# A change to a kernel

A Trainium2 kernel in Tile for eight cores. Each change is traced through the code before it is run; then its result is given, and at the end why.

## The inputs

From the reference program:

~~~python
kernel_name = 'mk_recurrent_d1_jaxref_r8_d90832'
~~~

The reference program's inputs, by name, type and shape, before any split over the cores:

~~~text
L0_attn_hidden_states: bfloat16 [8, 512, 128]
L0_attn_Wq: bfloat16 [128, 128]
L0_attn_bq: bfloat16 [128]
L0_attn_Wk: bfloat16 [128, 128]
L0_attn_bk: bfloat16 [128]
L0_attn_Wv: bfloat16 [128, 128]
L0_attn_bv: bfloat16 [128]
L0_attn_Wo: bfloat16 [384, 128]
L0_attn_bo: bfloat16 [128]
L0_attn_Wg: bfloat16 [128, 3]
L0_attn_bg: bfloat16 [3]
L0_attn_Wc: bfloat16 [512, 128]
L0_attn_bc: bfloat16 [128]
L0_attn_Ws: bfloat16 [128, 1]
L0_attn_bs: bfloat16 [1]
L0_ffn_Wq: bfloat16 [1024, 128]
L0_ffn_keys: bfloat16 [8, 32, 2, 64]
L0_ffn_W_down: bfloat16 [8192, 128]
L0_ffn_W_up: bfloat16 [8192, 128]
~~~

## The kernel

This version passes the check below. Lines that stand in the diff are not repeated here, as marked.

~~~python
import numpy as np
# ... lines 2 to 8 stand in the diff
    logical_to_physical_core_id,
)
F = mybir.dt.float32
B = mybir.dt.bfloat16
H = mybir.dt.float16
A = mybir.AluOpType
AF = mybir.ActivationFunctionType
X = mybir.AxisListType.X
SCALE = float(1.0 / np.sqrt(8.0))
# ... lines 18 to 23 stand in the diff
    rows = [(2, 2), (2, 3), (2, 4), None, None, None, (4, 2), (3, 2), (3, 3)]
    rows += [(0, j) for j in range(16)]
    rows += [(i, 0) for i in range(1, 16)] + [None]
    rows += [(1, j) for j in range(1, 8)] + [None] * 3 + [(i, 1) for i in range(7, 1, -1)]
    assert len(rows) == NE
    return rows
def constants():
    tri = (np.arange(128)[:, None] < np.arange(128)[None, :]).astype(np.float16)
    iota = np.broadcast_to(np.arange(1, 65, dtype=np.float16), (128, 64))
    sel = np.zeros((256, NE), np.float16)
    for e, ij in enumerate(candidates()):
        if ij is not None:
            sel[ij[0] * 16 + ij[1], e] = 1.0
    sel = sel.reshape(2, 128, NE).transpose(1, 0, 2).reshape(128, 2 * NE)
    return np.concatenate([tri, iota, sel], axis=1)
def window_mask():
    w = np.arange(4)[:, None]
    q = np.arange(128)[None, :]
    k = np.arange(80)[None, :]
    ind = (q // 32 == w).astype(np.float32)
    msk = np.where((k >= 16 * w) & (k < 16 * w + 32), 0.0, -1.0e30).astype(np.float32)
    return np.concatenate([ind, msk], axis=1)
def kernel(tc, ins, outs):
    nc = tc.nc
    out = outs[0]
    x = ins["L0_attn_hidden_states"]
    g = lambda n: ins["L0_attn_" + n]
    wdn, wup, wqf, keys = (ins["L0_ffn_" + n] for n in ("W_down", "W_up", "Wq", "keys"))
    ctab = constants()
    NCST = ctab.shape[1]
    cst = nc.inline_tensor(ctab, name="cst")
# ... lines 55 to 61 stand in the diff
        def T(name, shape, dt):
# ... lines 63 to 68 stand in the diff
            out=xs[:].rearrange("p (a b) d -> p a (b d)", a=2),
            in_=x[0].rearrange("(a p b) d -> p a (b d)", a=2, b=2),
        )
        keyn = T("keyn", [128, 2, 128], B)
        nc.sync.dma_start(
            out=keyn[:], in_=keys[:, :, :, :].rearrange("(a h) k p d -> (h k) a (p d)", a=2)
        )
        wqr = T("wqr", [64, 8, 2, 128], B)
        wq_v = wqf[:, :].rearrange("(p h e s) k -> p e h (s k)", p=2, h=8, s=2)
        for p in range(2):
            nc.sync.dma_start(
                out=wqr[32 * p : 32 * p + 32].rearrange("e h s k -> e h (s k)"), in_=wq_v[p]
            )
        cs = T("cs", [128, NCST], H)
        nc.sync.dma_start(out=cs[:], in_=cst[:, :])
        wa = T("wa", [128, 3, 128], B)
        for i, n in enumerate(("Wq", "Wk", "Wv")):
            nc.sync.dma_start(out=wa[:, i, :], in_=g(n)[:, :])
        wdr = T("wdr", [128, 2, 128], B)
        nc.sync.dma_start(out=wdr[:], in_=wdn[0:256, :].rearrange("(c r) d -> r c d", c=2))
        wur = T("wur", [128, 2, 128], B)
        nc.sync.dma_start(out=wur[:], in_=wup[0:256, :].rearrange("(c r) d -> r c d", c=2))
        wo = T("wo", [128, 3, 128], B)
        nc.sync.dma_start(out=wo[:], in_=g("Wo")[:, :].rearrange("(c d) k -> d c k", c=3))
        wc = T("wc", [128, 4, 128], B)
        nc.sync.dma_start(out=wc[:], in_=g("Wc")[:, :].rearrange("(c d) k -> d c k", c=4))
# ... lines 95 to 118 stand in the diff
        mv = T("mv", [128, 4, 2], F)
        lv = T("lv", [128, 4], F)
# ... lines 121 to 136 stand in the diff
            for b in range(2):
                mm(xt_ps[:, b, :], xnh[:, 2 * a + b, :], idh, start=True, stop=True)
# ... lines 139 to 184 stand in the diff
                mm(
                    s_ps[:].rearrange("q k p h -> q (k p h)"),
                    xtile(c),
                    mh[:].rearrange("q k p h -> q (k p h)"),
# ... lines 189 to 198 stand in the diff
        nc.gpsimd.memset(ws2[:, 1:2], 1.0)
        wmb = T("wmb", [4, 208], B)
# ... lines 201 to 214 stand in the diff
        sc_ps = bank("sc_ps", [128, 512])
        for c in range(4):
            mm(
                sc_ps[:, 128 * c : 128 * c + 128],
                ncol[:, c : c + 1].to_broadcast([128, 128]),
                idf[:],
                start=True,
                stop=True,
            )
        lg = T("lg", [128, 4], F)
# ... lines 225 to 243 stand in the diff
            ioh.unsqueeze(1).to_broadcast([128, 4, 64]),
# ... lines 245 to 346 stand in the diff
        wt = T("wt", [128, 3, 128], B)
        nc.scalar.copy(wt[:], wt_ps[:])
        av_ps = bank("av_ps", [128, 512])
        wo_f = wo[:].rearrange("d c k -> d (c k)")
        mm(av_ps[:, 0:128], wt[:, 0, :], wt[:, 1, :], start=True, stop=True)
        mm(av_ps[:, 128:512], wt[:, 2, :], wo_f, start=True, stop=True)
        av = T("av", [128, 512], H)
        nc.scalar.copy(av[:], av_ps[:])
        qa = av[:, 0:128]
        vo_w = lambda i: av[:, 128 + 128 * i : 256 + 128 * i]
        cb_ps = bank("cb_ps", [128, 512])
        mm(cb_ps[:, 384:385], wt[:, 1, :], bcol[:, 0:1], start=True, stop=True)
        mm(cb_ps[0:1, 0:384], bcol[:, 2:3], wo_f, start=True, stop=True)
        cq = T("cq", [128, 1], F)
        nc.scalar.copy(cq[:], cb_ps[:, 384:385])
        bvo = T("bvo", [1, 384], H)
        nc.scalar.copy(bvo[:], cb_ps[0:1, 0:384])
        g_ps = bank("g_ps", [128, 4, 3])
        for c in range(4):
            mm(g_ps[:, c, :], ones[0:1, :], brow[:, 128:131], start=True, stop=False)
            mm(g_ps[:, c, :], xth[:, 128 * c : 128 * c + 128], wg[:], start=False, stop=True)
# ... lines 368 to 375 stand in the diff
        sm = T("sm", [128, 12], F)
        nc.gpsimd.memset(sm[:], 1.0)
        nc.gpsimd.tensor_scalar(sm[:, 5:9], gsum[:], 1e-6, None, A.add)
        q_ps = bank("q_ps", [128, 512])
        mm(q_ps[:, 0:272], qa, xth[:, 0:272], start=True, stop=True)
        qw = T("qw", [128, 16, 32], H)
        act(qw[:, :, 0:16], q_ps[:, 0:256].rearrange("d (w i) -> d w i", i=16), AF.Identity, bias=cq[:])
        act(qw[:, :, 16:32], q_ps[:, 16:272].rearrange("d (w i) -> d w i", i=16), AF.Identity, bias=cq[:])
        xc_ps = bank("xc_ps", [128, 512])
        for r in range(4):
            mm(
                xc_ps[:, 0:128],
                wc[:, r, :],
                xth[:].rearrange("d (n r) -> d r n", r=4)[:, r, :],
                start=(r == 0),
                stop=(r == 3),
            )
        xc = T("xc", [128, 128], H)
        act(xc[:], xc_ps[:, 0:128], AF.Identity, bias=bcf[:])
# ... lines 395 to 429 stand in the diff
        mm(vc_ps[:], ones[0:1, :], bvo[:, 0:128], start=True, stop=False)
# ... lines 431 to 441 stand in the diff
        ptt(fac[:, 4:5], rc[:, 4:5], gn[:, 0:1], A.mult)
        for i, (lo, n) in enumerate(cuts):
            act(pg[:, lo : lo + n], pr[:, lo : lo + n], AF.Identity, scale=fac[:, i : i + 1])
        pt_ps = bank("pt_ps", [128, 640], H)
        for i in range(4):
            nc.tensor.transpose(pt_ps[0:80, 128 * i : 128 * i + 128], pg[:, 80 * i : 80 * i + 80], idh)
        nc.tensor.transpose(pt_ps[:, 512:640], pg[:, 320:448], idh)
        pt = T("pt", [128, 704], H)
        nc.scalar.copy(pt[0:80, 0:512], pt_ps[0:80, 0:512])
        nc.scalar.copy(pt[:, 512:640], pt_ps[:, 512:640])
        xq_ps = bank("xq_ps", [128, 512])
        for c in range(4):
            mm(xq_ps[:, 0:64], xnh[:, c, :], sel[:, c, :], start=(c == 0), stop=(c == 3))
        xq = T("xq", [128, 64], H)
        nc.scalar.copy(xq[:], xq_ps[:, 0:64])
        mm(xq_ps[:, 64:128], qa, xq[:], start=True, stop=True)
        qs = T("qs", [128, 64], H)
        act(qs[:], xq_ps[:, 64:128], AF.Identity, bias=cq[:])
        mm(xq_ps[0:64, 128:192], qs[:], xq[:], start=True, stop=True)
        mm(xq_ps[0:64, 256:384], ones[0:1, 0:64], bvo[:, 128:256], start=True, stop=False)
# ... lines 462 to 474 stand in the diff
        nc.tensor.transpose(ps2[:], pg[0:64, 448:512], idh[0:64, 0:64])
        nc.scalar.copy(pt[0:64, 640:704], ps2[:])
        y_t = [bank(f"y_ps{a}", [128, 2, 128]) for a in range(2)]
        even = lambda lo, n, rows: pt[0:rows, lo : lo + n].rearrange("k (p b) -> k b p", b=2)
        for c in (2, 3, 0, 1):
            a, b = c // 2, c % 2
            o = y_t[a][:, b, :]
            if b == 0:
                bo2 = brow[:, 0:128].unsqueeze(1).to_broadcast([1, 2, 128])
                mm(y_t[a][:], ones[0:1, :], bo2, start=True, stop=False, **kw)
            mm(o, xtile(c), idh, start=False, stop=False, **kw)
            for s in range(2):
                gi = 2 * a + s
                mm(
                    y_t[a][64 * s : 64 * s + 64, b, :], even(128 * gi, 128, 80)[:, b, :], vw[:, gi, :],
                    start=False, stop=(s == 1 and c == 3), **kw,
                )
            if a == 0:
                mm(y_t[a][0:64, b, :], even(512, 128, 128)[:, b, :], vc[:], start=False, stop=False, **kw)
        for b in range(2):
            mm(y_t[0][0:32, b, :], even(640, 64, 64)[:, b, :], vs[:], start=False, stop=(b == 1), **kw)
        s1 = T("s1", [128, 4], F)
        s2 = T("s2", [128, 4], F)
        rs2 = T("rs2", [128, 4], F)
        nb2 = T("nb2", [128, 4], F)
        var2 = T("var2", [128, 4], F)
        sh = T("sh", [128, 4, 128], H)
        pts = nc.gpsimd.tensor_scalar
        for a in (1, 0):
            sl = slice(2 * a, 2 * a + 2)
            for c in (2 * a, 2 * a + 1):
                y = y_t[a][:, c % 2, :]
                act(junk[:, 0:128], y, AF.Identity, accum_out=s1[:, c : c + 1])
                act(junk[:, 128:256], y, AF.Square, accum_out=s2[:, c : c + 1])
            pts(s1[:, sl], s1[:, sl], -1.0 / 128, None, A.mult)
            pts(s2[:, sl], s2[:, sl], 1.0 / 128, 4e-6, A.mult, A.add)
            ptt(var2[:, sl], s1[:, sl], s1[:, sl], A.mult)
            ptt(var2[:, sl], s2[:, sl], var2[:, sl], A.subtract)
            ptt(rs2[:, sl], var2[:, sl], half[:, sl], A.pow)
            ptt(nb2[:, sl], s1[:, sl], rs2[:, sl], A.mult)
            for c in (2 * a, 2 * a + 1):
                act(
# ... lines 517 to 542 stand in the diff
            vtt(at[:], wt_acc[:], gv[:, b : b + n, :], A.mult)
            f_ps = bank(f"f_ps{k}", [128, n, 128])
            for cc in range(n):
# ... lines 546 to 551 stand in the diff
            vtt(res[:], v[:], xs[:, sl, :], A.add)
            return res
        def send(cc, k, c0, n, res):
            sem = cc.sems[k]
            a, b = c0 // 2, c0 % 2
            ov = out[:, 256 * a : 256 * a + 256, :].rearrange("r (p b) d -> p r b d", b=2)[:, :, b : b + n, :]
            for arm in tc.SwitchCoreId([mybir.EngineType.Pool, mybir.EngineType.SP], n=128):
                rank = arm.logical % 8
                first = arm.logical - rank
                phys = [
                    logical_to_physical_core_id(first + r, arm.node_id_4, trn_type="TRN2") for r in range(8)
                ]
                pa = PhysicalAddress.from_phys(phys[0], node_id=arm.node_id_4)
                cc.remote_dma(
                    every[k][:, rank, :, :],
                    res[:],
                    remote_sem=sem,
                    dma_engine_mask=get_dma_mask_from_physical(int(arm) % 128, phys[0]),
                    pid=pa.pnc,
                    routing_id=pa.rid,
                )
                if rank == 0:
                    total = sum(bin(get_dma_mask_from_physical(p, phys[0])).count("1") for p in phys)
                    cc.wait_inc(sem, total, acquire=[every[k][:]])
                    nc.sync.dma_start(
                        out=ov.rearrange("p r b d -> p r (b d)") if n == 2 else ov[:, :, 0, :],
                        in_=every[k][:].rearrange("p r b d -> p r (b d)"),
                    )
# ... lines 580 to 600 stand in the diff
~~~

## The check

Each version is built for the chip and then run in the instruction-level simulator with its race detector on. The run must end, and the outputs must be finite and agree with the reference within bounds. A version can fail by a data race, a semaphore race, a deadlock, NaN or inf, wrong values, a read of memory that it has not written, or a refusal by the build. The simulator fills memory that was never written with NaN and refuses most reads of bytes that still belong to an earlier tile. Tile gives a tile its slot at its first write; tiles of one tag take their slots in the order in which the code first writes them, while other ready work may be reordered; a deadlock over slots is found when the kernel is built. The race detector takes semaphore waits and drains, with what follows from them, as order. Queue order serves between TensorE's matmuls and transposes, except in the row-tile case below; on another engine it does not order a compute instruction's write after an earlier compute instruction's read, whatever the distance. It also counts as data races, when nothing orders them, two engines on one PSUM bank and 32-partition quadrant, reads included; two matmuls from different row tiles of one tiling mode into one bank and quadrant; and two Pool instructions in which different Q7 cores both read or both write the same 16 partitions, the cores being counted from each operand's start partition. A wait on an engine's compute instruction covers its earlier compute instructions. Most reads of SBUF or PSUM bytes last written under another tensor's name are refused, padding included.

## Change 1, to the kernel above

~~~diff
--- before.py
+++ after.py
@@ -2,7 +2,6 @@
 import concourse.bass as bass
 import concourse.tile as tile
 from concourse import mybir
-from concourse.masks import make_identity
 from concourse.libnrt import (
     PhysicalAddress,
     get_dma_mask_from_physical,
@@ -18,6 +17,7 @@
 PAD = -60000.0
 NE = 57
 E0, A0, B0, V0, U0, NR = 32, 41, 57, 73, 89, 105
+FILL = [4, 14, 2, 2, 4, 10, 8, 10, 4, 20, 12]
 def input_shard_spec():
     return {"L0_attn_hidden_states": (("core_a", "core_b", "hbm"), None, None)}
 def candidates():
@@ -55,7 +55,11 @@
     wmk = nc.inline_tensor(window_mask(), name="wmk")
     mm = nc.tensor.matmul
     act = nc.scalar.activation
-    vtt = nc.vector.tensor_tensor
+    class Pinned:
+        def __getattr__(self, name):
+            return lambda *a, **k: tc.keep_in_program_order(getattr(nc.vector, name)(*a, **k))
+    V = Pinned()
+    vtt = V.tensor_tensor
     with tc.tile_pool(name="sb", bufs=1) as sb, tc.tile_pool(
         name="ps", bufs=8, space=bass.MemoryType.PSUM
     ) as psp:
@@ -63,6 +67,7 @@
             return sb.tile(shape, dt, name=name)
         def bank(name, shape, dt=F):
             return psp.tile(shape, dt, name=name, tag="bank")
+        kw = dict(skip_group_check=True)
         nc.scalar.preload_act_table_set("natural_log_exp_and_others")
         xs = T("xs", [128, 4, 128], B)
         nc.sync.dma_start(
@@ -95,24 +100,32 @@
         wm = T("wm", [4, 208], F)
         nc.sync.dma_start(out=wm[:], in_=wmk[:, :])
         epsc = T("epsc", [128, 1], F)
-        nc.vector.memset(epsc[:], 1e-5)
+        V.memset(epsc[:], 1e-5)
         ones = T("ones", [128, 128], H)
-        nc.vector.memset(ones[:], 1.0)
+        V.memset(ones[:], 1.0)
         idt = T("idt", [128, 128], H)
-        make_identity(nc, idt[:])
+        V.memset(idt[:], 0.0)
+        pin = tc.keep_in_program_order
+        one = nc.gpsimd.to_reg(1.0)
+        pin(
+            nc.gpsimd.affine_select(
+                out=idt[:], in_=idt[:], compare_op=A.not_equal, fill=one, base=0,
+                pattern=[[-1, 128]], channel_multiplier=1,
+            )
+        )
         idh = idt[:]
         half = T("half", [128, 4], F)
-        nc.vector.memset(half[:], -0.5)
+        V.memset(half[:], -0.5)
         ws2 = T("ws2", [128, 2], B)
-        nc.gpsimd.dma_start(out=ws2[:, 0:1], in_=g("Ws")[:, :])
+        pin(nc.gpsimd.dma_start(out=ws2[:, 0:1], in_=g("Ws")[:, :]))
         bcol = T("bcol", [128, 3], B)
         for i, n in enumerate(("bq", "bc", "bv")):
-            nc.gpsimd.dma_start(out=bcol[:, i : i + 1], in_=g(n)[:].rearrange("(d o) -> d o", o=1))
+            pin(nc.gpsimd.dma_start(out=bcol[:, i : i + 1], in_=g(n)[:].rearrange("(d o) -> d o", o=1)))
         wg = T("wg", [128, 3], B)
-        nc.gpsimd.dma_start(out=wg[:], in_=g("Wg")[:, :])
+        pin(nc.gpsimd.dma_start(out=wg[:], in_=g("Wg")[:, :]))
         brow = T("brow", [1, 132], B)
-        nc.gpsimd.dma_start(out=brow[:, 128:131], in_=g("bg")[:].rearrange("(o d) -> o d", o=1))
-        nc.gpsimd.dma_start(out=brow[:, 0:128], in_=g("bo")[:].rearrange("(o d) -> o d", o=1))
+        pin(nc.gpsimd.dma_start(out=brow[:, 128:131], in_=g("bg")[:].rearrange("(o d) -> o d", o=1)))
+        pin(nc.gpsimd.dma_start(out=brow[:, 0:128], in_=g("bo")[:].rearrange("(o d) -> o d", o=1)))
         trih, ioh = cs[:, 0:128], cs[:, 128:192]
         selm = lambda c: cs[:, 192 + NE * c : 192 + NE * (c + 1)]
         st = T("st", [128, 4, 6], F)
@@ -121,16 +134,25 @@
         rstd = T("rstd", [128, 4], F)
         xnh = T("xnh", [128, 4, 128], H)
         xth = T("xth", [128, 512], H)
-        def ln_half(a):
+        kt = T("kt", [64, 2, 256], B)
+        mh = T("mh", [128, 32, 2, 8], H)
+        xab = [tuple(T(f"x{n}{hf}", [128, 32, 2, 2, 8], H) for n in "ab") for hf in range(2)]
+        S_t = [T(f"S{hf}", [128, NR, 16], H) for hf in range(2)]
+        def xtile(c):
+            a, b = c // 2, c % 2
+            return xth[:, 256 * a : 256 * a + 256].rearrange("d (p b) -> d b p", b=2)[:, b, :]
+        def ln_stats(a):
             for c in (2 * a, 2 * a + 1):
-                nc.vector.bn_stats(st[:, c, :], xs[:, c, :])
+                V.bn_stats(st[:, c, :], xs[:, c, :])
+        def ln_aggr(a):
             for c in (2 * a, 2 * a + 1):
-                nc.vector.bn_aggr(mv[:, c, :], st[:, c, :])
+                V.bn_aggr(mv[:, c, :], st[:, c, :])
             s2 = slice(2 * a, 2 * a + 2)
             act(lv[:, s2], mv[:, s2, 1], AF.Ln, bias=epsc[:])
             act(rstd[:, s2], lv[:, s2], AF.Exp, scale=-0.5)
+        def ln_apply(a):
             for c in (2 * a, 2 * a + 1):
-                nc.vector.tensor_scalar(
+                V.tensor_scalar(
                     xnh[:, c, :], xs[:, c, :], mv[:, c, 0:1], rstd[:, c : c + 1], A.subtract, A.mult
                 )
             xt_ps = bank(f"xt_ps{a}", [128, 2, 128])
@@ -139,46 +161,29 @@
             nc.scalar.copy(
                 xth[:, 256 * a : 256 * a + 256].rearrange("d (p b) -> d b p", b=2), xt_ps[:]
             )
-        def xtile(c):
-            a, b = c // 2, c % 2
-            return xth[:, 256 * a : 256 * a + 256].rearrange("d (p b) -> d b p", b=2)[:, b, :]
-        xr_ps = bank("xr_ps", [128, 4, 128])
-        for c in range(4):
-            mm(xr_ps[:, c, :], xs[:, c, :], idh, start=True, stop=True)
-        xrt = T("xrt", [128, 4, 128], B)
-        nc.scalar.copy(xrt[:], xr_ps[:])
-        kt_ps = bank("kt_ps", [64, 2, 256])
-        for a in range(2):
-            kv = keyn[:, a, :].rearrange("q (e s) -> q s e", s=2)
-            for s in range(2):
-                mm(kt_ps[:, s, 128 * a : 128 * a + 128], kv[:, s, :], idh, start=True, stop=True)
-        kt = T("kt", [64, 2, 256], B)
-        nc.scalar.copy(kt[:], kt_ps[:])
-        mh = T("mh", [128, 32, 2, 8], H)
-        for p in range(2):
-            m_ps = bank(f"m_ps{p}", [128, 8, 32])
-            for h in range(8):
+        def fold_keys():
+            kt_ps = bank("kt_ps", [64, 2, 256])
+            for a in range(2):
+                kv = keyn[:, a, :].rearrange("q (e s) -> q s e", s=2)
                 for s in range(2):
-                    mm(
-                        m_ps[:, h, :],
-                        wqr[32 * p : 32 * p + 32, h, s, :],
-                        kt[32 * p : 32 * p + 32, s, 32 * h : 32 * h + 32],
-                        start=(s == 0),
-                        stop=(s == 1),
-                    )
-            eng = (nc.scalar.copy, nc.vector.tensor_copy)[p]
-            eng(mh[:, :, p, :].rearrange("q k h -> q h k"), m_ps[:])
-        ln_half(0)
-        xab = []
-        S_t = []
-        for hf in range(2):
-            xa = T(f"xa{hf}", [128, 32, 2, 2, 8], H)
-            xb = T(f"xb{hf}", [128, 32, 2, 2, 8], H)
-            xab.append((xa, xb))
-            S = T(f"S{hf}", [128, NR, 16], H)
-            S_t.append(S)
+                    mm(kt_ps[:, s, 128 * a : 128 * a + 128], kv[:, s, :], idh, start=True, stop=True)
+            nc.scalar.copy(kt[:, 0, :], kt_ps[:, 0, :])
+            V.tensor_copy(kt[:, 1, :], kt_ps[:, 1, :])
+        def fold_queries():
+            for p in range(2):
+                m_ps = bank(f"m_ps{p}", [128, 8, 32])
+                for h in range(8):
+                    for s in range(2):
+                        mm(
+                            m_ps[:, h, :],
+                            wqr[32 * p : 32 * p + 32, h, s, :],
+                            kt[32 * p : 32 * p + 32, s, 32 * h : 32 * h + 32],
+                            start=(s == 0),
+                            stop=(s == 1),
+                        )
+                eng = (nc.scalar.copy, V.tensor_copy)[p]
+                eng(mh[:, :, p, :].rearrange("q k h -> q h k"), m_ps[:])
         def sims_half(hf):
-            xa, xb = xab[hf]
             for cc in (1, 0):
                 c = 2 * hf + cc
                 s_ps = bank(f"s_ps{c}", [128, 32, 2, 8])
@@ -189,10 +194,22 @@
                     start=True,
                     stop=True,
                 )
-                evac = nc.vector.tensor_copy if (hf, cc) == (0, 1) else nc.scalar.copy
-                evac(xa[:, :, :, cc, :], s_ps[:])
+                evac = V.tensor_copy if (hf, cc) == (0, 1) else nc.scalar.copy
+                evac(xab[hf][0][:, :, :, cc, :], s_ps[:])
+        ln_stats(0)
+        ln_aggr(0)
+        ln_stats(1)
+        fold_keys()
+        ln_apply(0)
+        ln_aggr(1)
+        fold_queries()
+        ln_apply(1)
         sims_half(0)
-        ln_half(1)
+        xr_ps = bank("xr_ps", [128, 4, 128])
+        for c in range(4):
+            mm(xr_ps[:, c, :], xs[:, c, :], idh, start=True, stop=True)
+        xrt = T("xrt", [128, 4, 128], B)
+        nc.scalar.copy(xrt[:], xr_ps[:])
         sims_half(1)
         idf = T("idf", [128, 128], F)
         nc.gpsimd.tensor_copy(idf[:], idh)
@@ -201,14 +218,157 @@
         nc.gpsimd.tensor_copy(wmb[:], wm[:])
         bcf = T("bcf", [128, 1], F)
         nc.gpsimd.tensor_copy(bcf[:], bcol[:, 1:2])
-        kw = dict(skip_group_check=True)
+        wdu_ps = bank("wdu_ps", [128, 256])
+        for c in range(2):
+            mm(wdu_ps[:, 0:NE], wdr[:, c, :], selm(c), start=(c == 0), stop=(c == 1))
+        for c in range(2):
+            mm(wdu_ps[0:NE, 128:256], selm(c), wur[:, c, :], start=(c == 0), stop=(c == 1))
+        wdt = T("wdt", [128, NE], B)
+        nc.scalar.copy(wdt[:], wdu_ps[:, 0:NE])
+        wu = T("wu", [NE, 128], B)
+        nc.scalar.copy(wu[:], wdu_ps[0:NE, 128:256])
+        ht_ps = bank("ht_ps", [NE, 512])
+        mm(ht_ps[:], wdt[:], xth[:], start=True, stop=True)
+        gt = T("gt", [NE, 512], F)
+        act(gt[:], ht_ps[:], AF.Gelu)
+        for S in S_t:
+            for lo, n in ((35, 3), (72, 1), (80, 3)):
+                nc.gpsimd.memset(S[:, lo : lo + n, :], PAD)
+        def clean(src, dst, n):
+            v = src.rearrange("q (b n) l -> q b n l", n=n)
+            w = dst.rearrange("q (b n) l -> q b n l", n=n)
+            m = n // 2
+            return [
+                lambda: vtt(w[:, :, 0:m, :], v[:, :, 0:m, :], v[:, :, m:n, :], A.max),
+                lambda: vtt(w[:, :, m:n, :], v[:, :, 0:m, :], v[:, :, m:n, :], A.min),
+            ]
+        def odd_even(src, dst, p, k):
+            v = src.rearrange("q (b n) l -> q b n l", n=2 * p)
+            w = dst.rearrange("q (b n) l -> q b n l", n=2 * p)
+            j = 0 if k == p else k
+            def pairs(t, which):
+                t = t[:, :, j : 2 * p - j, :].rearrange("q b (g z) l -> q b g z l", z=2 * k)
+                return t[:, :, :, k * which : k * which + k, :].rearrange("q b g i l -> q b g (i l)")
+            def first():
+                if j:
+                    ends = lambda t: t.rearrange("q b (m j) l -> q b m (j l)", j=j)[:, :, :: 2 * p // j - 1, :]
+                    nc.gpsimd.tensor_copy(ends(w), ends(v))
+                vtt(pairs(w, 0), pairs(v, 0), pairs(v, 1), A.max)
+            return [first, lambda: vtt(pairs(w, 1), pairs(v, 0), pairs(v, 1), A.min)]
+        def sort_steps(hf):
+            cur, nxt = (t[:].rearrange("q k p c h -> q k (p c h)") for t in xab[hf])
+            steps = []
+            for p in (1, 2, 4, 8):
+                k = p
+                while k >= 1:
+                    steps.append(odd_even(cur, nxt, p, k))
+                    cur, nxt = nxt, cur
+                    k //= 2
+            def merge(dst, src):
+                return [lambda: vtt(dst[:, 0:16], src[:, 0:16], src[:, 16:32][:, ::-1, :], A.max)]
+            steps.append(merge(nxt, cur))
+            cur, nxt = nxt, cur
+            for n in (16, 8, 4, 2):
+                steps.append(clean(cur[:, 0:16], nxt[:, 0:16], n))
+                cur, nxt = nxt, cur
+            return steps, cur[:, 0:16]
+        def cand_steps(hf, srt, tt):
+            S = S_t[hf]
+            sx, sy = srt[:, :, 0:16], srt[:, :, 16:32]
+            def bc(ap, n):
+                return ap.to_broadcast([128, n, 16])
+            zy = lambda j, n=1: S[:, A0 + j : A0 + j + n]
+            zx = lambda i, n=1: S[:, B0 - 1 + i : B0 - 1 + i + n]
+            return [
+                lambda: tt(S[:, A0 : A0 + 16], sy, bc(sy[:, 0:1], 16), A.subtract),
+                lambda: tt(S[:, B0 : B0 + 15], sx[:, 1:16], bc(sx[:, 0:1], 15), A.subtract),
+                lambda: tt(S[:, V0 : V0 + 7], zy(1, 7), bc(zx(1), 7), A.add),
+                lambda: tt(S[:, V0 + 10 : V0 + 16], zx(2, 6)[:, ::-1], bc(zy(1), 6), A.add),
+                lambda: tt(S[:, E0 : E0 + 3], zy(2, 3), bc(zx(2), 3), A.add),
+                lambda: tt(S[:, E0 + 6 : E0 + 8], zx(3, 2)[:, ::-1], bc(zy(2), 2), A.add),
+                lambda: tt(S[:, E0 + 8 : E0 + 9], zx(3), zy(3), A.add),
+            ]
+        def threshold_steps(hf):
+            S = S_t[hf]
+            ex = T(f"ex{hf}", [128, NE, 16], H)
+            W1 = T(f"W1{hf}", [128, 40, 16], H)
+            W2 = T(f"W2{hf}", [128, 40, 16], H)
+            K = T(f"K{hf}", [128, 48, 16], H)
+            def first():
+                act(ex[:], S[:, E0 : E0 + NE], AF.Exp)
+                nc.gpsimd.tensor_copy(K[:, 37:38], S[:, E0 + 8 : E0 + 9])
+                vtt(S[:, U0 : U0 + 16], S[:, A0 : A0 + 16], S[:, B0 : B0 + 16][:, ::-1], A.max)
+            steps = [
+                [first],
+                clean(S[:, V0 : V0 + 32], S[:, 0:32], 16),
+                clean(S[:, 0:40], W1[:], 8),
+                clean(W1[:], W2[:], 4),
+                clean(W2[:], W1[:], 2),
+                [lambda: vtt(K[:, 0:16], W1[:, 0:16], W1[:, 16:32][:, ::-1], A.max)],
+                [lambda: vtt(K[:, 16:24], K[:, 0:8], K[:, 8:16], A.min)],
+                clean(K[:, 16:24], K[:, 24:32], 8),
+                clean(K[:, 24:32], K[:, 16:24], 4),
+                clean(K[:, 16:24], K[:, 24:32], 2),
+                [lambda: vtt(K[:, 32:37], K[:, 26:31], W1[:, 32:37][:, ::-1], A.min)],
+                [lambda: vtt(K[:, 38:42], K[:, 31:35], K[:, 34:38], A.max)],
+                [lambda: vtt(K[:, 42:44], K[:, 38:40], K[:, 40:42], A.max)],
+                [lambda: vtt(K[:, 44:45], K[:, 42:43], K[:, 43:44], A.max)],
+            ]
+            mk = T(f"mk{hf}", [128, NE, 16], H)
+            w = T(f"w{hf}", [128, NE, 16], H)
+            wn = T(f"wn{hf}", [128, NE, 16], H)
+            den = T(f"den{hf}", [128, 16], F)
+            rd = T(f"rd{hf}", [128, 1, 16], H)
+            def mask():
+                vtt(mk[:], S[:, E0 : E0 + NE], K[:, 44:45].to_broadcast([128, NE, 16]), A.is_ge)
+            def weigh():
+                vtt(w[:], ex[:], mk[:], A.mult)
+            def total():
+                V.tensor_reduce(den[:], w[:].rearrange("q e l -> q l e"), axis=X, op=A.add)
+            def invert():
+                with nc.allow_low_precision("softmax weights are held in fp16"):
+                    V.reciprocal(rd[:, 0, :], den[:])
+            steps += [[mask], [weigh], [total], [invert]]
+            return steps, wn, lambda l0, n: vtt(
+                wn[:, :, l0 : l0 + n], w[:, :, l0 : l0 + n], rd[:, :, l0 : l0 + n].to_broadcast([128, NE, n]),
+                A.mult,
+            )
+        def flat(steps):
+            return [f for step in steps for f in step]
+        def weave(main, other, every):
+            res, other = [], list(other)
+            for step in main:
+                res += step
+                for _ in range(every):
+                    if other:
+                        res.append(other.pop(0))
+            return res, other
+        sort0, srt0 = sort_steps(0)
+        sort1, srt1 = sort_steps(1)
+        ptt = nc.gpsimd.tensor_tensor
+        thr0, wn0, norm0 = threshold_steps(0)
+        thr1, wn1, norm1 = threshold_steps(1)
+        LAG = 3
+        queue = flat(sort0[:LAG])
+        q, rest = weave(sort0[LAG:], flat(sort1), 2)
+        queue += q
+        queue += [lambda: [f() for f in cand_steps(0, srt0, ptt)]]
+        queue += rest[:-2]
+        q, rest = weave(thr0[:-1], rest[-2:] + cand_steps(1, srt1, vtt) + flat(thr1[:-4]), 2)
+        queue += q + rest
+        queue.reverse()
+        def fill(n):
+            for _ in range(n):
+                if queue:
+                    queue.pop()()
         u_ps = bank("u_ps", [128, 8])
         for c in range(4):
             mm(u_ps[:, c : c + 1], xrt[:, c, :], ws2[:, 0:1], start=True, stop=True)
         mm(u_ps[:, 4:5], ones[:], ws2[:, 0:1], start=True, stop=True)
+        fill(FILL[0])
         ncol = T("ncol", [128, 6], F)
-        nc.vector.tensor_copy(ncol[:, 4:5], u_ps[:, 4:5])
-        nc.vector.scalar_tensor_tensor(
+        V.tensor_copy(ncol[:, 4:5], u_ps[:, 4:5])
+        V.scalar_tensor_tensor(
             ncol[:, 0:4], mv[:, :, 0], ncol[:, 4:5], u_ps[:, 0:4], A.mult, A.subtract
         )
         vtt(ncol[:, 0:4], ncol[:, 0:4], rstd[:], A.mult)
@@ -225,19 +385,22 @@
         junk = T("junk", [128, 512], H)
         for c in range(4):
             act(junk[:], sc_ps[:], AF.Sign, bias=ncol[:, c : c + 1], scale=-1.0, accum_out=lg[:, c : c + 1])
+        fill(FILL[1])
         mt = T("mt", [128, 2, 2], H)
-        nc.vector.tensor_scalar(mt[:].rearrange("p a b -> p (a b)"), lg[:], -384.0, None, A.is_le)
+        V.tensor_scalar(mt[:].rearrange("p a b -> p (a b)"), lg[:], -384.0, None, A.is_le)
         pos_ps = bank("pos_ps", [128, 2, 2])
         mm(pos_ps[:], trih, mt[:, :, 0:1].to_broadcast([128, 2, 2]), start=True, stop=False, **kw)
         mm(pos_ps[:], trih, mt[:, :, 1:2].to_broadcast([128, 2, 2]), start=False, stop=False, **kw)
         for b in range(2):
             mm(pos_ps[:, 1, :], ones[:], mt[:, 0, b : b + 1].to_broadcast([128, 2]), start=False, stop=False, **kw)
         mm(pos_ps[:, :, 1], idh, mt[:, :, 0], start=False, stop=True, **kw)
+        fill(FILL[2])
         pos = T("pos", [128, 4], H)
-        nc.vector.scalar_tensor_tensor(
+        V.scalar_tensor_tensor(
             pos[:], pos_ps[:].rearrange("p a b -> p (a b)"), 1.0, mt[:].rearrange("p a b -> p (a b)"),
             A.add, A.mult,
         )
+        fill(FILL[3])
         sel = T("sel", [128, 4, 64], H)
         vtt(
             sel[:],
@@ -245,102 +408,6 @@
             pos[:].unsqueeze(2).to_broadcast([128, 4, 64]),
             A.is_equal,
         )
-        for S in S_t:
-            for lo, n in ((35, 3), (72, 1), (80, 3)):
-                nc.gpsimd.memset(S[:, lo : lo + n, :], PAD)
-        def mirror(src, dst, n):
-            v = src.rearrange("q (b n) l -> q b n l", n=n)
-            w = dst.rearrange("q (b n) l -> q b n l", n=n)
-            m = n // 2
-            a0, a1 = v[:, :, 0:m, :], v[:, :, m:n, :][:, :, ::-1, :]
-            vtt(w[:, :, 0:m, :], a0, a1, A.max)
-            vtt(w[:, :, m:n, :][:, :, ::-1, :], a0, a1, A.min)
-        def clean(src, dst, n):
-            v = src.rearrange("q (b n) l -> q b n l", n=n)
-            w = dst.rearrange("q (b n) l -> q b n l", n=n)
-            m = n // 2
-            vtt(w[:, :, 0:m, :], v[:, :, 0:m, :], v[:, :, m:n, :], A.max)
-            vtt(w[:, :, m:n, :], v[:, :, 0:m, :], v[:, :, m:n, :], A.min)
-        def sort_half(hf):
-            cur, nxt = (t[:].rearrange("q k p c h -> q k (p c h)") for t in xab[hf])
-            for n in (2, 4, 8, 16):
-                mirror(cur, nxt, n)
-                cur, nxt = nxt, cur
-                k = n // 2
-                while k > 1:
-                    clean(cur, nxt, k)
-                    cur, nxt = nxt, cur
-                    k //= 2
-            vtt(nxt[:, 0:16], cur[:, 0:16], cur[:, 16:32][:, ::-1, :], A.max)
-            cur, nxt = nxt, cur
-            for n in (16, 8, 4, 2):
-                clean(cur[:, 0:16], nxt[:, 0:16], n)
-                cur, nxt = nxt, cur
-            return cur[:, 0:16]
-        def cand_half(hf, srt, eng):
-            S = S_t[hf]
-            tt = eng.tensor_tensor
-            sx, sy = srt[:, :, 0:16], srt[:, :, 16:32]
-            def bc(ap, n):
-                return ap.to_broadcast([128, n, 16])
-            zy = lambda j, n=1: S[:, A0 + j : A0 + j + n]
-            zx = lambda i, n=1: S[:, B0 - 1 + i : B0 - 1 + i + n]
-            tt(S[:, A0 : A0 + 16], sy, bc(sy[:, 0:1], 16), A.subtract)
-            tt(S[:, B0 : B0 + 15], sx[:, 1:16], bc(sx[:, 0:1], 15), A.subtract)
-            tt(S[:, V0 : V0 + 7], zy(1, 7), bc(zx(1), 7), A.add)
-            tt(S[:, V0 + 10 : V0 + 16], zx(2, 6)[:, ::-1], bc(zy(1), 6), A.add)
-            tt(S[:, E0 : E0 + 3], zy(2, 3), bc(zx(2), 3), A.add)
-            tt(S[:, E0 + 6 : E0 + 8], zx(3, 2)[:, ::-1], bc(zy(2), 2), A.add)
-            tt(S[:, E0 + 8 : E0 + 9], zx(3), zy(3), A.add)
-        def threshold_half(hf):
-            S = S_t[hf]
-            ex = T(f"ex{hf}", [128, NE, 16], H)
-            act(ex[:], S[:, E0 : E0 + NE], AF.Exp)
-            W1 = T(f"W1{hf}", [128, 40, 16], H)
-            W2 = T(f"W2{hf}", [128, 40, 16], H)
-            K = T(f"K{hf}", [128, 48, 16], H)
-            vtt(S[:, U0 : U0 + 16], S[:, A0 : A0 + 16], S[:, B0 : B0 + 16][:, ::-1], A.max)
-            clean(S[:, V0 : V0 + 32], S[:, 0:32], 16)
-            clean(S[:, 0:40], W1[:], 8)
-            clean(W1[:], W2[:], 4)
-            clean(W2[:], W1[:], 2)
-            vtt(K[:, 0:16], W1[:, 0:16], W1[:, 16:32][:, ::-1], A.max)
-            vtt(K[:, 16:24], K[:, 0:8], K[:, 8:16], A.min)
-            clean(K[:, 16:24], K[:, 24:32], 8)
-            clean(K[:, 24:32], K[:, 16:24], 4)
-            clean(K[:, 16:24], K[:, 24:32], 2)
-            nc.gpsimd.tensor_copy(K[:, 37:38], S[:, E0 + 8 : E0 + 9])
-            vtt(K[:, 32:37], K[:, 26:31], W1[:, 32:37][:, ::-1], A.min)
-            vtt(K[:, 38:42], K[:, 31:35], K[:, 34:38], A.max)
-            vtt(K[:, 42:44], K[:, 38:40], K[:, 40:42], A.max)
-            vtt(K[:, 44:45], K[:, 42:43], K[:, 43:44], A.max)
-            mk = T(f"mk{hf}", [128, NE, 16], H)
-            w = T(f"w{hf}", [128, NE, 16], H)
-            wn = T(f"wn{hf}", [128, NE, 16], H)
-            den = T(f"den{hf}", [128, 16], F)
-            rd = T(f"rd{hf}", [128, 1, 16], H)
-            return dict(S=S, ex=ex, thr=K[:, 44:45], mk=mk, w=w, wn=wn, den=den, rd=rd)
-        def mask_weights(q, l0, n):
-            sl = slice(l0, l0 + n)
-            vtt(
-                q["mk"][:, :, sl],
-                q["S"][:, E0 : E0 + NE, sl],
-                q["thr"][:, :, sl].to_broadcast([128, NE, n]),
-                A.is_ge,
-            )
-            vtt(q["w"][:, :, sl], q["ex"][:, :, sl], q["mk"][:, :, sl], A.mult)
-        def norm_weights(q, l0, n):
-            sl = slice(l0, l0 + n)
-            with nc.allow_low_precision("softmax weights are held in fp16"):
-                nc.vector.reciprocal(q["rd"][:, 0, sl], q["den"][:, sl])
-            vtt(q["wn"][:, :, sl], q["w"][:, :, sl], q["rd"][:, :, sl].to_broadcast([128, NE, n]), A.mult)
-        def den_dve(q, l0, n):
-            nc.vector.tensor_reduce(
-                q["den"][:, l0 : l0 + n],
-                q["w"][:, :, l0 : l0 + n].rearrange("q e l -> q l e"),
-                axis=X,
-                op=A.add,
-            )
         wt_ps = bank("wt_ps", [128, 3, 128])
         for i in range(3):
             mm(wt_ps[:, i, :], wa[:, i, :], idh, start=True, stop=True)
@@ -368,8 +435,9 @@
         eg = T("eg", [128, 4, 3], F)
         act(eg[:], g_ps[:], AF.Exp, scale=-1.0)
         nc.gpsimd.tensor_scalar(eg[:], eg[:], 1.0, None, A.add)
+        fill(FILL[4])
         gs = T("gs", [128, 4, 3], F)
-        nc.vector.reciprocal(gs[:], eg[:])
+        V.reciprocal(gs[:], eg[:])
         gsum = T("gsum", [128, 4], F)
         nc.gpsimd.tensor_tensor(gsum[:], gs[:, :, 0], gs[:, :, 1], A.add)
         nc.gpsimd.tensor_tensor(gsum[:], gsum[:], gs[:, :, 2], A.add)
@@ -395,35 +463,42 @@
         mm(xc_ps[:, 128:256], qa, xc[:], start=True, stop=True)
         qc = T("qc", [128, 128], H)
         act(qc[:], xc_ps[:, 128:256], AF.Identity, bias=cq[:])
-        a_ps = bank("a_ps", [128, 512])
+        a_ps = bank("a_ps", [128, 320])
+        mm(
+            a_ps[:].rearrange("q (g k) -> q g k", g=4), wmb[:, 0:128],
+            wmb[:, 128:208].unsqueeze(1).to_broadcast([4, 4, 80]), start=True, stop=False, **kw,
+        )
         for i in range(4):
-            o = a_ps[:, 80 * i : 80 * i + 80]
-            mm(o, wmb[:, 0:128], wmb[:, 128:208], start=True, stop=False)
             mm(
-                o,
+                a_ps[:, 80 * i : 80 * i + 80],
                 qw[:, 4 * i : 4 * i + 4, :].rearrange("d w i -> d (w i)"),
                 xth[:, 64 * i : 64 * i + 80],
                 start=False,
-                stop=True,
-            )
-        mm(a_ps[:, 320:448], qc[:], xc[:], start=True, stop=True)
+                stop=(i == 3),
+                **kw,
+            )
+        mm(xc_ps[:, 256:384], qc[:], xc[:], start=True, stop=True)
         mx = T("mx", [128, 6], F)
         nmx = T("nmx", [128, 6], F)
         pr = T("pr", [128, 512], H)
         pg = T("pg", [128, 512], H)
-        nc.vector.reduce_max(mx[:, 0:4], a_ps[:, 0:320].rearrange("q (g k) -> q g k", g=4), axis=X)
-        nc.vector.reduce_max(mx[:, 4:5], a_ps[:, 320:448], axis=X)
+        fill(FILL[5])
+        V.reduce_max(mx[:, 0:4], a_ps[:, 0:320].rearrange("q (g k) -> q g k", g=4), axis=X)
+        V.reduce_max(mx[:, 4:5], xc_ps[:, 256:384], axis=X)
         nc.gpsimd.tensor_scalar(nmx[:, 0:5], mx[:, 0:5], -SCALE, None, A.mult)
         cuts = [(80 * i, 80) for i in range(4)] + [(320, 128)]
         for i, (lo, n) in enumerate(cuts):
             act(
-                pr[:, lo : lo + n], a_ps[:, lo : lo + n], AF.Exp,
+                pr[:, lo : lo + n], a_ps[:, lo : lo + n] if i < 4 else xc_ps[:, 256:384], AF.Exp,
                 bias=nmx[:, i : i + 1], scale=SCALE, accum_out=sm[:, i : i + 1],
             )
         vw_ps = bank("vw_ps", [80, 4, 128])
+        mm(
+            vw_ps[:], ones[0:1, 0:80], bvo[:, 256:384].unsqueeze(1).to_broadcast([1, 4, 128]),
+            start=True, stop=False, **kw,
+        )
         for i in range(4):
-            mm(vw_ps[:, i, :], ones[0:1, 0:80], bvo[:, 256:384], start=True, stop=False)
-            mm(vw_ps[:, i, :], xth[:, 64 * i : 64 * i + 80], vo_w(2), start=False, stop=True)
+            mm(vw_ps[:, i, :], xth[:, 64 * i : 64 * i + 80], vo_w(2), start=False, stop=(i == 3), **kw)
         vw = T("vw", [80, 4, 128], H)
         nc.scalar.copy(vw[:], vw_ps[:])
         vc_ps = bank("vc_ps", [128, 128])
@@ -431,11 +506,11 @@
         mm(vc_ps[:], xc[:], vo_w(0), start=False, stop=True)
         vc = T("vc", [128, 128], H)
         nc.scalar.copy(vc[:], vc_ps[:])
+        fill(FILL[6])
         rc = T("rc", [128, 10], F)
-        nc.vector.reciprocal(rc[:, 0:9], sm[:, 0:9])
+        V.reciprocal(rc[:, 0:9], sm[:, 0:9])
         fac = T("fac", [128, 6], F)
         gn = T("gn", [128, 2], F)
-        ptt = nc.gpsimd.tensor_tensor
         ptt(fac[:, 0:4], rc[:, 0:4], rc[:, 5:9], A.mult)
         ptt(fac[:, 0:4], fac[:, 0:4], gs[:, :, 2], A.mult)
         ptt(gn[:], gs[:, 0, 0:2], rc[:, 5:6].to_broadcast([128, 2]), A.mult)
@@ -462,13 +537,15 @@
         mm(xq_ps[0:64, 256:384], xq[:], vo_w(1), start=False, stop=True)
         vs = T("vs", [64, 128], H)
         nc.scalar.copy(vs[:], xq_ps[0:64, 256:384])
-        nc.vector.reduce_max(mx[0:64, 5:6], xq_ps[0:64, 128:192], axis=X)
+        fill(FILL[7])
+        V.reduce_max(mx[0:64, 5:6], xq_ps[0:64, 128:192], axis=X)
         nc.gpsimd.tensor_scalar(nmx[0:64, 5:6], mx[0:64, 5:6], -SCALE, None, A.mult)
         act(
             pr[0:64, 448:512], xq_ps[0:64, 128:192], AF.Exp,
             bias=nmx[0:64, 5:6], scale=SCALE, accum_out=sm[0:64, 9:10],
         )
-        nc.vector.reciprocal(rc[0:64, 9:10], sm[0:64, 9:10])
+        fill(FILL[8])
+        V.reciprocal(rc[0:64, 9:10], sm[0:64, 9:10])
         ptt(fac[0:64, 5:6], rc[0:64, 9:10], gn[0:64, 1:2], A.mult)
         act(pg[0:64, 448:512], pr[0:64, 448:512], AF.Identity, scale=fac[0:64, 5:6])
         ps2 = bank("ps2", [64, 64], H)
@@ -517,26 +594,15 @@
                     sh[:, c, :], y_t[a][:, c % 2, :], AF.Identity,
                     bias=nb2[:, c : c + 1], scale=rs2[:, c : c + 1],
                 )
-        wdu_ps = bank("wdu_ps", [128, 256])
-        for c in range(2):
-            mm(wdu_ps[:, 0:NE], wdr[:, c, :], selm(c), start=(c == 0), stop=(c == 1))
-        for c in range(2):
-            mm(wdu_ps[0:NE, 128:256], selm(c), wur[:, c, :], start=(c == 0), stop=(c == 1))
-        wdt = T("wdt", [128, NE], B)
-        nc.scalar.copy(wdt[:], wdu_ps[:, 0:NE])
-        wu = T("wu", [NE, 128], B)
-        nc.scalar.copy(wu[:], wdu_ps[0:NE, 128:256])
-        srt0 = sort_half(0)
-        cand_half(0, srt0, nc.gpsimd)
-        srt1 = sort_half(1)
         every = [T(f"every{k}", [128, 8, n, 128], B) for k, n in enumerate((2, 1, 1))]
-        def final(k, c0, n, q):
+        def gather(k, c0, n, wn):
             l0 = 8 * (c0 % 2)
-            res = T(f"res{k}", [128, n, 128], B)
             wt_acc = bank(f"wt_acc{k}", [NE, n, 128])
             for cc in range(n):
                 for h in range(8):
-                    mm(wt_acc[:, cc, :], q["wn"][:, :, l0 + 8 * cc + h], idh, start=(h == 0), stop=(h == 7))
+                    mm(wt_acc[:, cc, :], wn[:, :, l0 + 8 * cc + h], idh, start=(h == 0), stop=(h == 7))
+            return wt_acc
+        def expert(k, c0, n, wt_acc):
             at = T(f"at{k}", [NE, n, 128], H)
             a, b = c0 // 2, c0 % 2
             gv = gt[:, 256 * a : 256 * a + 256].rearrange("e (p b) -> e b p", b=2)
@@ -546,6 +612,9 @@
                 mm(f_ps[:, cc, :], at[:, cc, :], wu[:], start=True, stop=True)
             u = T(f"u{k}", [128, n, 128], H)
             act(u[:], f_ps[:], AF.Silu)
+            return u
+        def result(k, c0, n, u):
+            res = T(f"res{k}", [128, n, 128], B)
             sl = slice(c0, c0 + n)
             v = T(f"v{k}", [128, n, 128], H)
             vtt(v[:], u[:], sh[:, sl, :], A.mult)
@@ -580,21 +649,28 @@
         with tc.collective(
             replica_groups=[list(range(8))], shared_outs=[e[:] for e in every], sems=3
         ) as cc:
-            q0 = threshold_half(0)
-            mask_weights(q0, 0, 16)
-            cand_half(1, srt1, nc.vector)
-            q1 = threshold_half(1)
-            ht_ps = bank("ht_ps", [NE, 512])
-            mm(ht_ps[:], wdt[:], xth[:], start=True, stop=True)
-            gt = T("gt", [NE, 512], F)
-            act(gt[:], ht_ps[:], AF.Gelu)
-            den_dve(q0, 0, 16)
-            norm_weights(q0, 0, 16)
-            res = final(0, 0, 2, q0)
-            send(cc, 0, 0, 2, res)
-            for k in range(2):
-                mask_weights(q1, 8 * k, 8)
-                den_dve(q1, 8 * k, 8)
-                norm_weights(q1, 8 * k, 8)
-                res = final(1 + k, 2 + k, 1, q1)
-                send(cc, 1 + k, 2 + k, 1, res)
+            fill(FILL[9])
+            thr0[-1][0]()
+            fill(1)
+            norm0(0, 16)
+            wt0 = gather(0, 0, 2, wn0)
+            fill(FILL[10])
+            u0 = expert(0, 0, 2, wt0)
+            fill(len(queue))
+            tail = flat(thr1[-4:])
+            tail[0]()
+            tail[1]()
+            tail[2]()
+            res0 = result(0, 0, 2, u0)
+            tail[3]()
+            send(cc, 0, 0, 2, res0)
+            norm1(0, 8)
+            wt1 = gather(1, 2, 1, wn1)
+            norm1(8, 8)
+            wt2 = gather(2, 3, 1, wn1)
+            u1 = expert(1, 2, 1, wt1)
+            u2 = expert(2, 3, 1, wt2)
+            res1 = result(1, 2, 1, u1)
+            send(cc, 1, 2, 1, res1)
+            res2 = result(2, 3, 1, u2)
+            send(cc, 2, 3, 1, res2)
~~~

### Trace

1. The hunks, in diff order:
   - Import: `make_identity` is dropped. `FILL`, eleven counts, is added.
   - `Pinned`/`V`: every vector call goes through `tc.keep_in_program_order`. `kw` is defined earlier.
   - Identity: vector memset of `idt`, then a Pool `affine_select` in place. Pool DMAs are pinned.
   - Layer norm is split into stats, aggr and apply. Key and query folds become functions; `kt`, `mh`, `xab`, `S_t` are allocated early. `kt_ps` is evacuated in two halves.
   - `xr_ps` moves after `sims_half(0)`; `wdu_ps`, `ht_ps`, `gt` and the PAD memsets of `S` move up.
   - The sort becomes an odd-even merge network. Sort, candidate and threshold work become closures in `queue`, popped by `fill(n)`.
   - `fill(FILL[0..8])` is placed through the attention code.
   - `a_ps` shrinks to 320 columns with one mask matmul; the 128-column scores go to `xc_ps[:, 256:384]`; `vw_ps` gets one bias matmul.
   - `final` is split into `gather`, `expert`, `result`; the collective block is rewritten.

2. Identity. `V.memset(idt[:], 0.0)` writes all of `idt`. The select keeps `in_` where `-i + p` is not 0 and fills 1.0 on the diagonal, which is the identity. The operands are SBUF only, so Pool may touch them. The memset writes the bytes before the select reads them, and Tile orders the two engines. Closed.

3. Early order. `ln_aggr(0)` follows `ln_stats(0)`; `ln_apply(0)` reads `mv` and `rstd` written in `ln_aggr(0)`; `fold_queries` reads `kt`, whose two slices 0 and 1 are both written in `fold_keys`. `sims_half(0)` reads `xth` chunks 0 and 1 and `mh`, both p slices written. `ncol` needs `mv` and `rstd` for all four chunks, done by `ln_aggr(1)`. Closed.

4. PSUM slots. Is there a point with more than eight live tiles of tag "bank"? `kt_ps`, `xt_ps`, `m_ps`, `s_ps`, `xr_ps`, `wdu_ps` and `ht_ps` are each read directly after being written. Later `xc_ps` and `a_ps` overlap, then `y_ps0/1`. Code order never holds eight of them, and the closures write no PSUM. Pinning follows code order, so no cycle is visible. Closed.

5. Shared attention banks. `a_ps` opens with one start over all 320 columns, then four accumulating matmuls into 80-column parts. The Trainium skill (PSUM) says a first matmul clears the written bits of a whole 2 KiB bank on its quadrants and sets those of its own columns; here all 320 columns are set by it, so the later ones add. `vw_ps` does the same over 4 x 128 columns. In `xc_ps` each new start comes after the earlier group ended, and data is kept. Closed.

6. Sort network. For p = 2, k = 2: j = 0, pairs (0,2),(1,3). For k = 1: j = 1, the slice 1:3 pairs (1,2), and `ends` copies indices 0 and 3 (step 2*2//1 - 1 = 3). For p = 8, k = 1: slice 1:15, seven pairs, `ends` at 0 and 15. That is Batcher's odd-even merge, descending because `pairs(w, 0)` takes the max. Ten steps end in `xa`, `merge` writes `xb[:, 0:16]`, four cleans end in `xb`. The `ends` copies and the pairs cover all rows of `w`. Operands have at most three free dims. Closed.

7. Queue length. `sort_steps` gives 10 odd-even steps of 2, 1 merge of 1, 4 cleans of 2: 15 steps, 29 closures.
   - `flat(sort0[:3])`: 6.
   - `weave(sort0[3:], flat(sort1), 2)`: 12 main steps with 23 closures, plus 24 from sort1, so 47. `rest` is 5.
   - The candidate lambda for half 0: 1. It runs after all of sort0.
   - `rest[:-2]`: 3.
   
   The running total is 57.

   The threshold steps are: `[first]`, four cleans, max, min, three cleans, four single steps, then mask, weigh, total, invert. That is 18 steps and 25 closures. `thr0[:-1]` is 17 steps, 24 closures, whose last is `total`. The others are 2 + 7 + 21 = 30, all used up by step 15. This weave has 54 closures. The whole queue is 111, and `total` for half 0 is number 111.

8. Pops before the collective. `fill` pops one closure per count. FILL[0] to FILL[8] are 4, 14, 2, 2, 4, 10, 8, 10, 4. The running sums are 4, 18, 20, 22, 26, 36, 44, 54, 58. The inputs of these 58 closures are present: `xab`, `sort0` results, the PAD rows and the seven candidate writes to `S0`. Number 58 is `first` of half 0, which reads `S0` after the candidate lambda at number 54. Closed for these.

9. The collective block begins `fill(FILL[9])`, 20 pops, reaching 78. The next line is `thr0[-1][0]()`, which is `invert` of half 0: `V.reciprocal(rd[:, 0, :], den[:])`. Has `den0` been written by then? Its only writer is `total`, closure 111.

   What is closure 78? The last weave ends its steps at offsets 3, 7, 11, 15, 19, 22, and so on. Number 78 is offset 21, inside the sixth step: the max into `K[:, 0:16]` has been issued and one interleaved closure of half 1. Mask, weigh and total of half 0 have not been issued.

10. Could the count be off by enough to save it? With no interleaving of half 1 at all in this weave, `total` would still stand at 57 + 24 = 81, past 78. The omitted lines cannot hold more `fill` calls, since they are unchanged and `fill` is new in this diff. So `den0` is read before anything is written to it.

11. Does Tile's reordering rescue it? The read is traced before the write, so `total` becomes a write after that read, never its producer; the pinned vector order also keeps `invert` before `total`. The simulator's unwritten memory is NaN, and Tile gives `den0` its slot only at its first write, so the read has neither data nor an earlier writer.

12. The next lines repeat the fault. `fill(1)` brings the count to 79. `norm0(0, 16)` reads `w[:, :, 0:16]` of half 0, whose writer `weigh` is also unissued (offset 53 of the weave, number 110). `gather(0, 0, 2, wn0)` then feeds the result to the matmuls. `fill(FILL[10])` reaches only 91; `fill(len(queue))` issues `weigh` and `total` after `wn0` has already been consumed.

13. Remaining places. The tail for half 1 is in order: after `fill(len(queue))` the queue is empty, `tail[0..3]` are mask, weigh, total, invert, then `norm1(0, 8)` and `norm1(8, 8)` before their gathers. `gt` and `wu` are written early. `sh` is written before `result`. The three sends keep the semaphore index k and the order 0, 1, 2. Closed.

14. Weighing. Only steps 9 to 12 stay open, and the fault is certain on every schedule: the reciprocal of `den0` and the product with `w0` are issued before their only writers. The forecast is that the version fails with a read of memory never written, at `V.reciprocal(rd[:, 0, :], den[:])`. NaN further on, or a build-time complaint about a tile with no first write, would be other faces of the same fault.

Verdict before the run: it reads memory that it has not written, or goes out of bounds (chance of passing: 4 in 100).

### Result

The version read memory that it had not written, or went out of bounds.

~~~text
concourse.bass_interp.WorkerFailure: Worker process crashed during simulation: 1 (exit code 1), 2 (exit code 1), 3 (exit code 1), 4 (exit code 1), 5 (exit code 1), 6 (exit code 1), 7 (exit code 1), 8 (exit code 1)
Worker 1 raised RuntimeError: Attempt to read data for sbuf tensor den0_279 (id: 52) accessed memory that's uninitialized
(The other workers' errors are in this exception's `raised`, and on stderr.)
~~~

## Trying a fix

Steps 7 to 12 found this fault. `den0` in the message is half 0's denominator, and all 8 workers fail alike. Its writer `total` is closure 111, but only 78 are popped before `thr0[-1][0]()`. Ratio 1 brings `total` to 97; FILL[9] = 40 reaches 98 and leaves 13 for `fill(1)` and `FILL[10]`.

~~~diff
--- before.py
+++ after.py
@@ -18,5 +18,5 @@
 NE = 57
 E0, A0, B0, V0, U0, NR = 32, 41, 57, 73, 89, 105
-FILL = [4, 14, 2, 2, 4, 10, 8, 10, 4, 20, 12]
+FILL = [4, 14, 2, 2, 4, 10, 8, 10, 4, 40, 12]
 def input_shard_spec():
     return {"L0_attn_hidden_states": (("core_a", "core_b", "hbm"), None, None)}
@@ -355,5 +355,5 @@
         queue += [lambda: [f() for f in cand_steps(0, srt0, ptt)]]
         queue += rest[:-2]
-        q, rest = weave(thr0[:-1], rest[-2:] + cand_steps(1, srt1, vtt) + flat(thr1[:-4]), 2)
+        q, rest = weave(thr0[:-1], rest[-2:] + cand_steps(1, srt1, vtt) + flat(thr1[:-4]), 1)
         queue += q + rest
         queue.reverse()
~~~

The last weave becomes 24 + 17 closures with 13 left over, 111 in all. Mask, weigh and total of half 0 precede pop 98, so the reciprocal and `norm0` read written data. Half 1 keeps its own order and drains before its tail. The count has one closure to spare. The main risk is a race or wrong value in the reordered collective part, which the crash hid. Chance of passing: 86 in 100.

The patched version passed the check.

The run confirms the new counts, not the chip, where nothing was run. The patch cures the fault: `weigh` and `total` now come before `invert`. It gives up one of two half-1 closures per step in the last weave and issues 40 closures, not 20, before the reciprocal. The two hunks were not run apart; by the counts neither is enough alone: with ratio 1 only, 78 pops fall short of `total` at 97, and with FILL[9] = 40 only, 98 pops fall short of `total` at 111. "all 8 workers fail alike" overstates: all exited with code 1, but only worker 1's error is printed. The early `w0` read is mended too.

## Why change 1 failed

The deciding rule is Tile's: it orders accesses to a tile as they are traced, so a write issued later cannot feed an earlier read. In the kernel before change 1, `den_dve(q0, 0, 16)` stood before `norm_weights(q0, 0, 16)` and protected this reciprocal.

A chip would be harmed too (not run): by the code, the reciprocal and the product in `norm0` would use whatever bytes lay in `den0` and `w0`, so the first two chunks' expert weights would be wrong.

The trace in hindsight. The forecast was right. Steps 9 and 10 decided it, and both hold. Step 10's claim about the omitted lines is an inference from their being unchanged.

The result settles step 14's alternatives: the build went through, and the simulator refused the read of `den0` before any NaN was reported. The further early read in step 12, of `w0` in `norm0(0, 16)`, was never reached in the failing run. The patched version lacks it, because `weigh` also stands inside the 98 closures popped first.

To carry over. When work is moved into a queue drained by hand-set counts and a consumer is called outside it, take, for each tile that the consumer reads, the last queued writer whose data it needs, and count that writer's queue position against the pops made before the call, or drain up to that writer by name.
